# A change to a kernel

A Trainium2 kernel in raw Bass. Each change is traced through the code before it is run; then its result is given, and at the end why.

## The inputs

The reference program's inputs, by name, type and shape:

~~~text
L0_attn_x: float32 [4, 1024, 128]
L0_attn_slope_rate: float32 [8, 1, 1]
L0_attn_qkvu_w: float32 [512, 128]
L0_attn_qkvu_b: float32 [512]
L0_attn_out_w: float32 [128, 128]
L0_attn_out_b: float32 [128]
L0_attn_theta: float32 [8, 1, 16]
L0_ffn_wqkv: float32 [2, 128, 1536]
L0_ffn_q_scale: float32 [2, 64]
L0_ffn_k_scale: float32 [2, 64]
L0_ffn_wo: float32 [2, 512, 128]
L0_ffn_ln_g: float32 [2, 128]
L0_ffn_ln_b: float32 [2, 128]
L0_ffn_w1: float32 [2, 128, 682]
L0_ffn_b1: float32 [2, 682]
L0_ffn_w2: float32 [2, 341, 128]
L0_ffn_b2: float32 [2, 128]
L1_attn_wave_w: float32 [16, 128]
L1_attn_wave_b: float32 [16]
L1_attn_kernel_w: float32 [512, 128]
L1_attn_kernel_b: float32 [512]
L1_attn_out_w: float32 [128, 128]
L1_ffn_gate_w: float32 [128, 8]
L1_ffn_gate_b: float32 [8]
L1_ffn_w1: float32 [8, 128, 128]
L1_ffn_b1: float32 [8, 128]
L1_ffn_w2: float32 [8, 128, 128]
L1_ffn_b2: float32 [8, 128]
L1_ffn_w3: float32 [8, 128, 128]
L1_ffn_b3: float32 [8, 128]
~~~

## The kernel

This version passes the check below. Parts that the changes do not touch are left out, as marked.

~~~python
import math
from contextlib import ExitStack
import concourse.bass as bass
from concourse import mybir
F32 = mybir.dt.float32
BF16 = mybir.dt.bfloat16
I32 = mybir.dt.int32
U32 = mybir.dt.uint32
ALU = mybir.AluOpType
ACT = mybir.ActivationFunctionType
AXX = mybir.AxisListType.X
P = 128
B, N, D = 4, 1024, 128
T = N // P
BLK = 512
J = N // BLK
TB = BLK // P
LN_EPS = 1e-5
H, HD = 8, 16
G = 2
RMS_EPS = 1e-6
TWO_PI_HI, TWO_PI_MID, TWO_PI_LO = 6.28125, 0.0019350051879882812, 3.0199159819e-07
PI_IN = 3.1415925
ROUND = 12582912.0
LAYERS, HB, DH, WIN = 2, 8, 64, 64
INNER = HB * DH
PAIRS = HB // 2
HID = int(D * 4 * 2 / 3)
FB = -(-HID // P)
FW = [min(P, HID - P * i) for i in range(FB)]
HALF = P // 2
MASKED = -1e30
S, KS = 33, 64
CW = 2 * H + H * S
SC = 3
NCH = S // SC
CHUNKS = T * NCH
BCH = TB * NCH
GB = 6
LAG = 2
HALF_TABLE = 2 * NCH - 1
E_ = 8
EARLY = B - 1
def ap3(tensor_ap, dims):
    return bass.AP(tensor=tensor_ap.tensor, offset=tensor_ap.offset, ap=[tensor_ap.ap[0]] + [list(d) for d in dims])
def plan(steps):
    where, nxt, turns = {}, {}, {}
    for part_, b, what, *a in steps:
        for key, pool in KEYS[part_][what](*a):
            i = nxt.get(pool, 0)
            bank = pool[i % len(pool)]
            nxt[pool] = i + 1
            where[(b, *key)] = (bank, turns.get(bank, 0))
            turns[bank] = turns.get(bank, 0) + 1
    return where, turns
PROJ, SCORE, TURN, CB = ("pa", "pb"), ("sc",), ("ta", "tb"), ("c0", "c1")
FIRST_AT = (0.0, 27.61, 55.22, 82.83)
SECOND_AT = (0.0, 27.61, 55.22, 82.83)
TAIL_AT = 21.94
SECOND_LAYER = 9.0
OPENING_AT = (-10.02, -8.96, -8.18, -7.82, -7.49, -7.26, -7.09, -6.96, -6.78, -6.42, -6.24, -6.23, -5.49, -4.17, -3.83, -3.72, -3.41, -3.27, -3.2, -2.79, -2.78, -2.77, -2.76, -2.75, -2.49, -2.42, -2.27, -2.26, -2.25, -2.24, -2.23, -2.22, -2.19, -2.18, -2.13, -0.83)
DENSE_AT = ((5.59, 5.61, 5.89, 6.03, 6.23, 6.61), (9.33, 9.57, 9.81, 9.82, 10.54, 10.77), (14.63, 14.84, 15.16, 15.84, 16.08, 16.75, 17.15, 17.74), (18.22, 18.4, 18.45, 19.2, 19.51, 19.63, 20.16, 20.81))
HEAD_AT = ((17.93, 17.99, 18.0, 18.13, 18.14, 18.21, 19.38), (21.23, 21.24, 22.92, 23.7, 24.34, 25.36))
CHUNK = (0, 8, 9, 30, 45, 60, 75, 88)
CHUNK_AT = (19.61, 21.76, 23.16, 28.75, 33.26, 37.56, 41.27, 45.64)
SUM_LAG = 0.42
AT = {
# ... lines 68 to 71 left out
NORMS = (0, 1, 2, 3, 4, 6, 5, 7)
def norm_steps(m):
    return [("mean", m), ("var", m)]
def feed_forward_steps(l, j):
    return norm_steps(2 + 2 * l + j) + [("ff", l, j, f) for f in range(FB)] + [("down", l, j)]
def opening_steps():
    steps = [("zero",), ("xT",)] + [("kq", i) for i in range(2 * J * G)] + [("vu",), ("kt",), ("u",), ("KV",), ("E", 0), ("E", 1), ("heads", 0), ("E", 2), ("heads", 1)]
    steps += [("square", 0), ("E", 3), ("heads", 2), ("rms", 0), ("heads", 3), ("y", 0), ("square", 1), ("ao", 0), ("rms", 1), ("mean", 0), ("y", 1), ("var", 0), ("ao", 1)]
    return steps + [("mean", 1), ("shift", 0, 0), ("var", 1), ("shift", 0, 1)]
# ... lines 81 to 97 left out
def chunk_time(n):
    k = max(i for i in range(len(CHUNK) - 1) if n >= CHUNK[i])
    return CHUNK_AT[k] + (CHUNK_AT[k + 1] - CHUNK_AT[k]) * (n - CHUNK[k]) / (CHUNK[k + 1] - CHUNK[k])
def second_times():
    lag = {"acc": SUM_LAG, "cT": SUM_LAG + 0.05, "co": SUM_LAG + 0.1}
    out = []
    for j in range(J):
        out += list(zip(HEAD_AT[j], second_head(j)))
    out.append((HEAD_AT[0][-1], ("w", 0)))
    for what, *a in second_steps()[HEAD:]:
        if what not in ("x2t", "wk", "pos"):
            out.append((chunk_time(when(what, *a)) + lag.get(what, 0), (what, *a)))
    return out
def schedule(e):
    out = []
    for b in range(B):
        out += [(FIRST_AT[b] + time, ("first", b, *step)) for time, step in first_times(e)]
        out += [(SECOND_AT[b] + time, ("second", b, *step)) for time, step in second_times() if b < B - 1 or time < TAIL_AT]
    return [step for _, step in sorted(out, key=lambda x: x[0])] + tail_steps()
def when(what, *a):
    if what == "w":
        return NCH * (a[0] - 1) + NCH // 2
    return BCH * (a[0] + 1) - 1 if what in ("cT", "co") else a[0]
def second_head(j):
    return [("x2t", j)] + [("wk", t) for t in range(TB * j, TB * (j + 1))] + [("pos", j)]
def second_steps():
    steps = second_head(0) + [("w", 0)]
    for n in range(CHUNKS + LAG):
        if n < CHUNKS:
            steps.append(("g", n))
            if n % NCH == NCH // 2 and n // NCH + 1 < T:
                steps.append(("w", n // NCH + 1))
        if n >= LAG:
            steps.append(("acc", n - LAG))
            if (n - LAG + 1) % BCH == 0:
                j = (n - LAG) // BCH
                steps += [("cT", j), ("co", j)]
        if n == HALF_TABLE - GB:
            steps += second_head(1)
    return steps
HEAD = 2 + TB + 1
OUT_A = (T, T, T, TB)
POS, POS_IDX = 11, 8
CLEAR = 14
GATING_0 = (1, 3, 12)
GATING_AT = (16, 18, 22, 24, 30, 36, 50)
QE = E_ * EARLY * J
QL = QE + E_
QA = QL + E_
def expert_part(q):
    if q < QE:
        m, k = divmod(q, E_ * J)
        return k // J, m, k % J
    return (q - QE) % E_, EARLY, (q - QE) // E_
def gating_steps(m):
    return [("x3T", m, j) for j in range(J)] + [("lg", m, j) for j in range(J)] + [("soft", m), ("rank", m), ("iT", m)]
def moe_steps(q0, q1, stages):
    out = []
    for q in range(q0, q1 + max(stages.values())):
        for what, lag in stages.items():
            if q0 <= q - lag < q1:
                out.append((what, q - lag))
    return out
def merge(main, side):
    out, done = [], 0
    for i, step in enumerate(main):
        out.append(step)
        while done < len(side) and (done + 1) * len(main) <= (i + 1) * len(side):
            out.append(side[done])
            done += 1
    return out + side[done:]
# ... lines 169 to 196 left out
FIRST_KEYS = {
# ... lines 198 to 225 left out
SECOND_KEYS = {
    "x2t": lambda j: [(("x2t", j), ("c1",) if j else PROJ)],
    "wk": lambda t: [(("wk", t), ("c1",) if t >= TB else PROJ)],
    "pos": lambda j: [], "w": lambda t: [], "g": lambda n: [], "cT": lambda j: [],
    "acc": lambda n: [(("sum", n // BCH), ("c0",))] if n % BCH == 0 else [],
    "co": lambda j: [(("co", j), ("c1",))],
}
MOE_BANKS = ("pa", "pb", "ta", "tb")
FINAL = ("c0", "c1", "pa", "pb", "ta", "tb", "c0", "c1")
MOE_KEYS = {
# ... lines 236 to 241 left out
KEYS = {"first": FIRST_KEYS, "second": SECOND_KEYS, "moe": MOE_KEYS}
def build(nc, A):
    where, turns = plan(schedule("pe"))
    with ExitStack() as ctx:
        def sb(name, shape, dt=F32):
            return ctx.enter_context(nc.sbuf_tensor(name, shape, dt))
        psum = {n: ctx.enter_context(nc.psum_tensor(n, [P, BLK], F32)) for n in ("pa", "pb", "ta", "tb", "c0", "c1")}
        psum["sc"] = ctx.enter_context(nc.psum_tensor("sc", [P, 2, BLK], F32))
# ... lines 250 to 280 left out
        def col(i, rows=P):
            return cols[0:rows, i:i + 1]
# ... lines 283 to 294 left out
        SIZE_A, SIZE_C = 11264, 10144
# ... lines 296 to 298 left out
        def part(which, *shape):
            n = 1
            for s in shape:
                n *= s
            at = used[which]
            used[which] = at + n
            v = (pool_c if which == "c" else pool_a)[:, at:at + n]
            if len(shape) == 1:
                return v
            names = " ".join(f"d{i}" for i in range(len(shape)))
            return v.rearrange(f"p ({names}) -> p {names}", **{f"d{i}": s for i, s in enumerate(shape)})
# ... lines 310 to 316 left out
        KV = part("a", T, D)
# ... lines 318 to 326 left out
        PT = part("b", 2, PAIRS, 2, P)
# ... lines 328 to 336 left out
        rsum = sb("rsum", [P, 2, HB])
        rinv = sb("rinv", [P, 2, HB])
        wk = part("c", T, CW)
        sgt = part("c", 2, T, H)
        fp = part("c", 4, T)
        pos = part("c", T, S)
        lo = part("c", T, S)
        tmp = pos
        frac = part("c", T * S, 2)
        idx = sb("idx", [P, T, S], U32)
        wlh = part("c", 2, S, 2, H)
        gat = part("c", GB, SC, 2 * D)
        zc = part("c", TB, D)
        cT = part("c", BLK)
        bn = sb("bn", [P, T, 6])
        mv = sb("mv", [P, T, 2])
        rst = sb("rst", [P, 2, T])
        x3 = x2tok
        lgs = sb("lgs", [E_, B, 3])
        gates = pool_a[:, 4 * N:5 * N].rearrange("p (k m c) -> p k m c", k=4, m=B)
        cnt, ind = gates[:, 0], gates[:, 1]
        prT, wt = (gates[:, k].rearrange("p m (t e) -> p m t e", t=T) for k in (2, 3))
        fin = pool_c[:, 0:B * N].rearrange("p (t d) -> p t d", d=D)
        few = pool_c[:, B * N:B * N + 12 * B * T].rearrange("p (k c) -> p k c", c=B * T)
        fbn = few[:, 0:6, :].rearrange("p k c -> p (k c)").rearrange("p (t c) -> p t c", c=6)
        fmv = few[:, 6:8, :].rearrange("p k c -> p (k c)").rearrange("p (t c) -> p t c", c=2)
        frs, fnb, ftmp = few[:, 8:10, :], few[:, 10, :], few[:, 11, :]
        x3T = pool_a[:, 5 * N:9 * N].rearrange("p (m n) -> p m n", m=B)
        h1s = pool_a[:, 9 * N:10 * N].rearrange("p (a b) -> p a b", a=2)
        h2s = pool_a[:, 10 * N:11 * N].rearrange("p (a b) -> p a b", a=2)
        ys4 = prob.rearrange("p a r e k -> p a (r e k)").rearrange("p a (c k) -> p (a c) k", k=BLK)
        ys8 = pool_a[:, 0:4 * N].rearrange("p (a k) -> p a k", k=BLK)
        csy = csT.rearrange("p g (a k) -> p (g a) k", k=BLK)
        wq = wqkv.rearrange("p l c -> p (l c)")
        vm = vmix.rearrange("p a h d -> p (a h d)")
        def ys(q):
            if QE <= q < QL:
                return ys8[:, q - QE, :]
            return csy[:, (q - QL) % 4, :] if q >= QL + 4 else ys4[:, (q - QL if q >= QL else q) % 4, :]
        def indT(m, at, n):
            return (vm[0:E_] if m == EARLY else wq[0:E_, N * m:N * (m + 1)])[:, at:at + n]
        mw = rot.rearrange("p l t a w c -> p l (t a w c)").rearrange("p l (e i d) -> p (l e) i d", i=4, d=D)
        rk1 = lnc[:, 0, :].rearrange("p (t e f) -> p t e f", t=T, e=E_)
        rk2 = lnc[:, 1, :].rearrange("p (t e f) -> p t e f", t=T, e=E_)
        def lgS(m):
            return (x1, xb)[m % 2][0:E_, 1:1 + N]
        vacc = sb("vacc", [P, E_])
        ones = sb("ones", [P, 1])
        wsum = keyT.rearrange("p a b c d -> p (a b c d)").rearrange("p (e d) -> p e d", e=E_)
        v8 = lnq[0:E_, 0, 0:D]
        assert max(used["a"], used["b"]) <= SIZE_A and used["c"] <= SIZE_C, used
        posr = pool_c[:, 0:N]
        ang = pool_c[:, N:3 * N].rearrange("p (g n) -> p g n", g=G)
        kk = pool_c[:, 3 * N:5 * N].rearrange("p (g n) -> p g n", g=G)
        rbase = pool_c[:, 5 * N:7 * N].rearrange("p (t c) -> p t c", t=T)
        qkscale = pool_c[:, 7 * N:7 * N + 512].rearrange("p (l c) -> p l c", l=LAYERS)
        tri = pool_c[:, 8 * N:8 * N + P]
        tables = [nc.dram_tensor(f"rows_of_x2_{i}", (N + 1, 2 * D), F32, kind="Internal").ap() for i in range(2)]
        x3_dram = nc.dram_tensor("x3_of_all", (B * N, D), F32, kind="Internal").ap()
        PER = {
            "x_loaded": 16, "a_rot": 8, "a_scan": 16, "a_state": 2, "a_zero": 1, "a_att": 1, "a_square": 2, "a_rstd": 2, "a_y": 3,
            "a_ln_square": 2, "a_ln_rstd": 2, "a_ln_out": 2, "ln_square": 6, "ln_rstd": 6, "ln_out": 6,
            "b_shift": 8, "b_square": 32, "b_ss": 32, "b_rn": 32, "b_sin": 16, "b_qk": 16,
            "b_max": 16, "b_recip": 16, "b_mix0": 256, "b_mix1": 256, "b_newton": 48, "c_newton": 8, "f_shift": 9, "f_edge": 1, "f_hn": 4, "f_res": 2,
            "c_silu": 2, "c_act": 4, "c_pos": 2 * POS, "c_w": T, "c_table0": 48, "c_table1": 48, "c_prod": CHUNKS, "c_acc": CHUNKS - J,
            **{f"c_gather{i}": 16 * SC * -(-(CHUNKS - i) // GB) for i in range(GB)},
            "c_z": 2, "c_bn": 16, "c_rstd": 4, "c_x3": 8, "c_saved0": 16, "c_saved1": 16,
        }
        SEM = {n: ctx.enter_context(nc.semaphore(n)) for n in PER}
        MOE = {n: ctx.enter_context(nc.semaphore(f"d_{n}")) for n in ("x3", "max", "exp", "rank", "relu", "experts", "weighted", "sum")}
        filled = {n: ctx.enter_context(nc.semaphore(f"{n}_filled")) for n in psum}
        drained = {n: ctx.enter_context(nc.semaphore(f"{n}_drained")) for n in psum}
        loaded0 = ctx.enter_context(nc.semaphore("first_weights_loaded"))
        loaded = ctx.enter_context(nc.semaphore("weights_loaded"))
        setup = {n: ctx.enter_context(nc.semaphore(f"setup_{n}")) for n in ("dve", "act", "pool", "ready")}
        last = {n: ctx.enter_context(nc.semaphore(f"final_{n}")) for n in ("filled", "vacc", "turned", "v8", "bn", "rstd", "newton", "out_a", "out_v", "stored")}
        def reach(eng, sem, value):
            if not isinstance(value, int) or value > 0:
                eng.wait_ge(sem, value)
                if not isinstance(value, int) and eng in (nc.gpsimd, nc.sync):
                    apart(eng)
        def apart(eng):
            eng.nop(nofuse=True)
        def norm(name, m):
            return ("a_" if m < 2 else "") + "ln_" + name, NORMS.index(m) - (0 if m < 2 else 2)
        def wait_norm(eng, name, m, b):
            sem, n = norm(name, m)
            wait(eng, sem, b, n + 1)
        def wait(eng, name, b, n):
            reach(eng, SEM[name], b * PER[name] + n)
        def wait_filled(eng, key, b):
            if b < 0:
                return
            bank, n = where[(b, *key)]
            reach(eng, filled[bank], n + 1)
            return psum[bank]
        def wait_drained(eng, key, b):
            if b >= 0:
                bank, n = where[(b, *key)]
                reach(eng, drained[bank], n + 1)
        def wait_free(eng, key, b):
            bank, n = where[(b, *key)]
            reach(eng, drained[bank], n)
            return psum[bank]
        def full(key, b):
            return filled[where[(b, *key)][0]]
        def empty(key, b):
            return drained[where[(b, *key)][0]]
        def moe_filled(eng, *key):
            return wait_filled(eng, key, B)
        def moe_drained(eng, *key):
            wait_drained(eng, key, B)
        def moe_free(eng, *key):
            return wait_free(eng, key, B)
        def moe_full(*key):
            return full(key, B)
        def moe_empty(*key):
            return empty(key, B)
        def run(eng, first, second, moe, order="pe"):
            for part_, b, *s in schedule(order):
                if part_ == "first":
                    first(b, *s)
                elif part_ == "second":
                    second(b, *s)
                else:
                    moe(*s)
        def chunk_added(eng, b, n):
            if n % BCH == BCH - 1:
                wait_filled(eng, ("sum", n // BCH), b)
            else:
                wait(eng, "c_acc", b, n + 1 - n // BCH)
        def attention_half(eng, b, j):
            if j:
                return wait_filled(eng, ("att",), b)[:, j, :]
            wait(eng, "a_att", b, 1)
            return psum["sc"][:, 0, :]
        def gel(l, j, f):
            return (lnc, lnq)[f % 2][:, (2 + 2 * l + j) % 2, :]
# ... lines 475 to 477 left out
        def at_start(b):
            return isinstance(b, int) and b == 0
        block = ctx.enter_context(nc.Block())
        @block.sync
        def _(sp):
            sp.wait_ge(setup["ready"], 1)
            def first(b, what, *a):
                if what == "xT" and not at_start(b):
                    wait(sp, "a_y", b - 1, 3)
                    sp.dma_start(xtok[:], A["batch"](A["x"], b)).then_inc(SEM["x_loaded"], 16)
                elif what == "v":
                    l, n = a
                    wait_drained(sp, ("vp", l, n), b)
                    i = T * l + n
                    for rows, at in ((slice(0, HALF), i % 3), (slice(HALF, P), (i + 1) % 3)):
                        sp.dma_start(vmix[rows, at], vring[rows, n % 2]).then_inc(SEM[f"b_mix{n % 2}"], 16)
            def second(b, what, *a):
                if what == "x2t":
                    j, = a
                    wait_drained(sp, ("x2t", j), b)
                    table = tables[b % 2]
                    if b > 1:
                        wait(sp, "c_prod", b - 1, 0)
                    landed, half = SEM[f"c_table{j}"], x2tok[:, TB * j:TB * (j + 1), :]
                    rows = table[:, D:2 * D]
                    sp.dma_start(table[1 + BLK * j:1 + BLK * (j + 1), 0:D].rearrange("(t p) d -> p t d", p=P), half).then_inc(landed, 16)
                    sp.dma_start(rows[BLK * j:BLK * (j + 1)].rearrange("(t p) d -> p t d", p=P), half).then_inc(landed, 16)
                    if j == 0:
                        sp.dma_start(table[0:1, 0:D], x2tok[0:1, 0, :]).then_inc(landed, 16)
                    else:
                        sp.dma_start(rows[N:N + 1], x2tok[P - 1:P, T - 1, :]).then_inc(landed, 16)
                elif what == "co":
                    j, = a
                    wait(sp, "c_x3", b, TB * (j + 1))
                    sp.dma_start(A["batch"](A["flat"](x3_dram), b)[:, TB * j:TB * (j + 1), :], x3[:, TB * j:TB * (j + 1), :]).then_inc(SEM[f"c_saved{j}"], 16)
            def load_x3(m):
                for j in range(J):
                    sp.wait_ge(SEM[f"c_saved{j}"], 16 * (m + 1))
                if m:
                    moe_filled(sp, "x3T", m - 1, J - 1)
                else:
                    wait(sp, "a_y", B - 1, 3)
                sp.dma_start(xtok[:], A["batch"](x3_dram, m)).then_inc(MOE["x3"], 16)
            def moe(what, *a):
                if what == "load":
                    load_x3(0)
                    wait(sp, "b_qk", B - 1, LAYERS * T)
                    for e in range(E_):
                        sp.dma_start(mw[:, e, 0:3, :], A["experts"][e]).then_inc(MOE["experts"], 16)
                        sp.dma_start(mw[:, e, 3, :], A["everywhere"](A["b3"], D * e, D)).then_inc(MOE["experts"], 16)
                elif what == "x3T" and a[1] == J - 1 and a[0] + 1 < EARLY:
                    load_x3(a[0] + 1)
            for dst, src in weight_loads[:n_first]:
                sp.dma_start(dst, src).then_inc(loaded0, 16)
            sp.dma_start(xtok[:], A["batch"](A["x"], 0)).then_inc(SEM["x_loaded"], 16)
            for dst, src in weight_loads[n_first:]:
                sp.dma_start(dst, src).then_inc(loaded, 16)
            run(sp, first, second, moe)
            for i in range(B * J):
                g, j = divmod(i, J)
                sp.wait_ge(last["out_a"], sum(OUT_A[:g]) + (OUT_A[g] if j else TB))
                if j:
                    sp.wait_ge(last["out_v"], T * (g + 1) - sum(OUT_A[:g + 1]))
                sp.dma_start(A["outv"](i), fin[:, TB * i:TB * (i + 1), :]).then_inc(last["stored"], 16)
            for j in range(J):
                sp.wait_ge(SEM[f"c_saved{j}"], 16 * B)
            sp.wait_ge(last["stored"], 16 * B * J)
        @block.gpsimd
        def _(pool):
            pool.sem_inc(setup["ready"], 1)
            nc.gpsimd.memset(x1[:, 0:1], 0.0)
            nc.gpsimd.memset(xb[:, 0:1], 0.0)
            nc.gpsimd.memset(xm[:, 0:1], 0.0)
            nc.gpsimd.memset(keyT[:], 0.0)
            nc.gpsimd.memset(none[:], 0.0)
            nc.gpsimd.memset(vmix[:], 0.0)
            nc.gpsimd.memset(vacc[:], 0.0)
            nc.gpsimd.memset(ones[:], 1.0)
            nc.gpsimd.memset(meanw[:], 1.0 / D).then_inc(setup["pool"], 1)
            pool.wait_ge(setup["pool"], 1)
            def first(b, what, *a):
                if what in ("S", "O"):
                    wait_filled(pool, (what, *a), b)
            def gather(b, n):
                if n == 0:
                    wait(pool, "c_table0", b, 48)
                if n % BCH == 0:
                    wait(pool, "c_pos", b, POS * (n // BCH) + POS_IDX)
                if n == HALF_TABLE:
                    wait(pool, "c_table1", b, 48)
                if n >= GB:
                    chunk_added(pool, b, n - GB)
                else:
                    chunk_added(pool, b - 1, CHUNKS - 1 - (CHUNKS - 1 - n) % GB)
                prev, of = (n - 1, b) if n else (CHUNKS - 1, b - 1)
                if of >= 0:
                    wait(pool, f"c_gather{prev % GB}", of, 16 * SC * (prev // GB + 1))
                t, c = divmod(n, NCH)
                for s in range(SC):
                    pool.indirect_dma_start(
                        gat[:, n % GB, s, :], None, tables[b % 2],
                        bass.IndirectOffsetOnAxis(ap=idx[:, t, SC * c + s:SC * c + s + 1], axis=0),
                    ).then_inc(SEM[f"c_gather{n % GB}"], 16)
            def second(b, what, *a):
                if what == "pos" and a[0] == 0:
                    for n in range(GB - 1):
                        gather(b, n)
                elif what == "g":
                    n = a[0] + GB - 1
                    if n < CHUNKS:
                        gather(b, n)
            def moe(what, *a):
                pass
            run(pool, first, second, moe)
        @block.scalar
        def _(act):
            act.wait_ge(setup["ready"], 1)
            act.wait_ge(loaded0, 16 * n_first)
            def angles():
                act.wait_ge(setup["dve"], 8)
                for g in range(G):
                    nc.scalar.activation(csT[:, g, :], ang[:, g, :], ACT.Sin).then_inc(setup["act"], 1)
            def decays():
                act.wait_ge(loaded, 16 * n_loads)
                for h in range(H):
                    nc.scalar.activation(emask[:, h % 4, h // 4, :], tri, ACT.Exp, scale=slope[:, h:h + 1])
                nc.scalar.activation(es[:], slope_c[:], ACT.Exp).then_inc(setup["act"], 1)
            def log_exp():
                nc.scalar.preload_act_table_set("natural_log_exp_and_others")
            def copy_out(key, dst, b, view=None):
                src = wait_filled(act, key, b)
                nc.scalar.copy(dst, src[:, :] if view is None else view(src)).then_inc(empty(key, b), 1)
            def tiles(n):
                return lambda s: s[:, :].rearrange("p (a b) -> p a b", a=n)
            def first(b, what, *a):
                if what == "xT":
                    for j in range(J):
                        if j == 0:
                            wait_drained(act, ("ao", J - 1), b - 1)
                        copy_out(("xT", j), xin[:, BLK * j:BLK * (j + 1)], b)
                elif what == "kq":
                    i, = a
                    src = wait_filled(act, ("kq", i), b)
                    wait(act, "b_qk", b - 1, LAYERS * T)
                    wait(act, "a_rot", b, i - 3)
                    nc.scalar.activation(silu4[:, i % 4, :], src[:, :], ACT.Silu, bias=kqb[:, i // 4, i % 2:i % 2 + 1]).then_inc(empty(("kq", i), b), 1)
                    if at_start(b) and i == 3:
                        angles()
                elif what == "kt":
                    log_exp()
                    if at_start(b):
                        decays()
                    wait(act, "a_rot", b, 8)
                    for p in range(T // 2):
                        copy_out(("kt", p), silu4[:, p, :], b)
                elif what == "u":
                    for j in range(J):
                        src = wait_filled(act, ("u", j), b)
                        wait_drained(act, ("xT", J - 1), b)
                        nc.scalar.activation(uT[:, BLK * j:BLK * (j + 1)], src[:, :], ACT.Identity, bias=col(UB)).then_inc(empty(("u", j), b), 1)
                elif what == "square":
                    j, = a
                    att = attention_half(act, b, j)
                    wait_norm(act, "out", NORMS[-1], b - 1)
                    nc.scalar.activation(lnq[:, j, :], att, ACT.Square).then_inc(SEM["a_square"], 1)
                elif what == "rms":
                    j, = a
                    src = wait_filled(act, ("rms", j), b)
# ... lines 646 to 711 left out
            def second(b, what, *a):
                if what == "x2t":
                    j, = a
                    wait(act, f"c_saved{j}", b, 0)
                    copy_out(("x2t", j), x2tok[:, TB * j:TB * (j + 1), :], b, tiles(TB))
                elif what == "pos":
                    j, = a
                    ts = slice(TB * j, TB * (j + 1))
                    wait_drained(act, ("wk", TB * (j + 1) - 1), b)
                    wait(act, "c_pos", b - 1, POS * (j + 1))
                    nc.scalar.activation(wk[:, ts], wk[:, ts], ACT.Silu).then_inc(SEM["c_silu"], 1)
                    wait(act, "c_silu", b, j + 1)
                    nc.scalar.activation(sgt[:, 0, ts], wk[:, ts, 0:H], ACT.Sigmoid).then_inc(SEM["c_act"], 1)
                    nc.scalar.activation(sgt[:, 1, ts], wk[:, ts, H:2 * H], ACT.Tanh).then_inc(SEM["c_act"], 1)
                    log_exp()
                elif what == "cT":
                    copy_out(("sum", a[0]), cT[:, :], b)
                elif what == "co":
                    j, = a
                    src = wait_filled(act, ("co", j), b)
                    nc.scalar.activation(zc[:], src[:, :].rearrange("p (a b) -> p a b", a=TB), ACT.Silu).then_inc(empty(("co", j), b), 1)
                    log_exp()
                    token_rstd(SEM["c_rstd"], lambda: wait(act, "c_bn", b, T * (j + 1)), lambda: wait(act, "c_rstd", b, 2 * j + 1), TB * j)
# ... lines 735 to 766 left out
            def token_rstd(sem, stats, logs, at):
                ts = slice(at, at + TB)
                stats()
                nc.scalar.activation(rst[:, 0, ts], mv[:, ts, 1], ACT.Ln, bias=col(EPS)).then_inc(sem, 1)
                logs()
                nc.scalar.activation(rst[:, 1, ts], rst[:, 0, ts], ACT.Exp, scale=-0.5).then_inc(sem, 1)
# ... lines 773 to 785 left out
        def _(dve):
            V = nc.vector
# ... lines 788 to 803 left out
            def shift(dst, src, j, sem):
                V.tensor_copy(dst[0:64], src[0:64, 1 + BLK * j:1 + BLK * (j + 1)]).then_inc(SEM[sem], 1)
                V.tensor_copy(dst[64:P], src[64:P, BLK * j:BLK * (j + 1)]).then_inc(SEM[sem], 1)
            def block_of(x, j):
                return x[:, 1 + BLK * j:1 + BLK * (j + 1)]
            def polish(r, x, t, sem, done):
                V.scalar_tensor_tensor(t, x, -0.5, r, ALU.mult, ALU.mult).then_inc(sem, 1)
                done(1)
                V.tensor_tensor(t, t, r, ALU.mult).then_inc(sem, 1)
                done(2)
                V.scalar_tensor_tensor(r, t, 1.5, r, ALU.add, ALU.mult).then_inc(sem, 1)
                done(3)
# ... lines 816 to 934 left out
                    i = T * l + t
                    wait(dve, "b_square", b, 2 * i + 2)
                    V.tensor_reduce(ssq[:, t % 2, 0, :], sq[:, :, :].rearrange("p w (h d) -> p (w h) d", h=HB), AXX, ALU.add).then_inc(SEM["b_ss"], 1)
                    wait(dve, "b_ss", b, 2 * i + 1)
                    V.tensor_scalar(ssq[:, t % 2, 0, :], ssq[:, t % 2, 0, :], 1e-24, None, ALU.max).then_inc(SEM["b_ss"], 1)
                elif what == "rn":
                    normalize(b, *a)
                elif what == "rot":
                    rotate(b, *a)
                elif what == "S":
                    l, n = a
                    sc = wait_filled(dve, ("S", l, n), b)
                    V.tensor_reduce(nmax[:, n % 2], sc[:, :, :].rearrange("p e (r k) -> p e r k", r=PAIRS), AXX, ALU.max,
                                    negate=True).then_inc(SEM["b_max"], 1)
                elif what == "R":
                    l, n = a
                    wait_drained(dve, ("S", l, n), b)
                    V.reciprocal(rinv[:, n % 2], rsum[:, n % 2]).then_inc(SEM["b_recip"], 1)
                elif what == "O":
                    l, n = a
                    if l + n:
                        wait_filled(dve, ("oT", *divmod(T * l + n - 1, T)), b)
                    wait(dve, "b_recip", b, T * l + n + 1)
                    src = wait_filled(dve, ("O", l, n), b)
                    V.tensor_tensor(otok.rearrange("p (h d) -> p h d", h=HB), src[:, :].rearrange("p (h d) -> p h d", h=HB),
                                    ap3(rinv[:, n % 2, :], [[1, HB], [0, DH]]), ALU.mult).then_inc(empty(("O", l, n), b), 1)
                elif what == "wo":
                    l, j = a
                    src = wait_filled(dve, ("wo", l, j), b)
                    V.tensor_tensor(block_of(xm, j), src[:, :], block_of((x1, xb)[l], j), ALU.add).then_inc(empty(("wo", l, j), b), 1)
                elif what == "ff":
                    l, j, f = a
                    w, key = FW[f], ("up", l, j, f)
                    src = wait_filled(dve, key, b)
                    wait_drained(dve, ("gate", l, j, f), b)
                    V.scalar_tensor_tensor(up[0:w, f, :], src[0:w, :], col(BA + FB * l + f, w), gel(l, j, f)[0:w],
                                           ALU.add, ALU.mult).then_inc(empty(key, b), 1)
                elif what == "down":
                    l, j = a
                    key = ("down", l, j)
                    src = wait_filled(dve, key, b)
                    dst = block_of(xb, j)
                    V.scalar_tensor_tensor(dst, src[:, :], col(B2 + l), block_of(xm, j), ALU.add, ALU.add).then_inc(empty(key, b), 1)
                    if l == LAYERS - 1:
                        wait_drained(dve, key, b)
                        V.tensor_tensor(dst, dst, block_of(x1, j), ALU.add).then_inc(SEM["f_res"], 1)
            def normalize(b, l, t):
                i = T * l + t
                wait(dve, "b_rn", b, 2 * i + 2)
                polish(ssq[:, t % 2, 1, :], ssq[:, t % 2, 0, :], newt[:, 0:16], SEM["b_newton"], lambda k: wait(dve, "b_newton", b, 3 * i + k))
                for w, key in enumerate((("qp", l, t), ("kp", l, t))):
                    src = wait_filled(dve, key, b)
                    V.tensor_tensor(qn[:, t % 2, w, :].rearrange("p (h d) -> p h d", h=HB), src[:, :].rearrange("p (h d) -> p h d", h=HB),
                                    ap3(ssq[:, t % 2, 1, HB * w:HB * (w + 1)], [[1, HB], [0, DH]]), ALU.mult).then_inc(empty(key, b), 1)
            def rotate(b, l, t):
                i = T * l + t
                wait_drained(dve, ("kp", l, t), b)
                if i:
                    wait_filled(dve, ("kT", *divmod(i - 1, T)), b)
                own = qn[:, t % 2]
                V.tensor_tensor(r2.rearrange("p w h (s d) -> p w h s d", s=2), bass.AP(tensor=own.tensor, offset=own.offset + 32, ap=[own.ap[0], [INNER, 2], [DH, HB], [-32, 2], [1, 32]]),
                                ap3(rot[:, l, t, 1, 0, :], [[DH, 2], [0, HB], [32, 2], [1, 32]]), ALU.mult).then_inc(SEM["b_sin"], 1)
                wait(dve, "b_sin", b, i + 1)
                V.tensor_tensor(own.rearrange("p w (h d) -> p w h d", h=HB), own.rearrange("p w (h d) -> p w h d", h=HB),
                                ap3(rot[:, l, t, 0, 0, :], [[DH, 2], [0, HB], [1, DH]]), ALU.mult).then_inc(SEM["b_qk"], 1)
            def token_polish(at, sem, done):
                ts = slice(at, at + TB)
                V.tensor_scalar(rst[:, 0, ts], mv[:, ts, 1], LN_EPS, None, ALU.add).then_inc(sem, 1)
                done(1)
                polish(rst[:, 1, ts], rst[:, 0, ts], newt[:, 0:TB], sem, lambda k: done(1 + k))
            def second(b, what, *a):
                if what == "wk":
                    t, = a
                    wait(dve, "c_w", b - 1, t + 1)
                    src = wait_filled(dve, ("wk", t), b)
                    V.tensor_tensor(wk[:, t, :], src[:, 0:CW], cb[:], ALU.add).then_inc(empty(("wk", t), b), 1)
                elif what == "pos":
                    positions(b, *a)
                elif what == "w":
                    t, = a
                    wait(dve, "c_pos", b, POS * (t // TB + 1))
                    wait(dve, "c_prod", b - (t < 2), NCH * (t - 1 + (T if t < 2 else 0)))
                    for c in range(2):
                        ins = V.tensor_tensor(
                            wlh[:, t % 2, :, c, :], ap3(wk[:, t, 2 * H:], [[1, S], [S, H]]),
                            ap3(frac[:, S * t:, c], [[2, S], [0, H]]), ALU.mult)
                    ins.then_inc(SEM["c_w"], 1)
                elif what == "g":
                    n, = a
                    t, c = divmod(n, NCH)
                    if c == 0:
                        wait(dve, "c_w", b, t + 1)
                    wait(dve, f"c_gather{n % GB}", b, 16 * SC * (n // GB + 1))
                    g4 = gat[:, n % GB].rearrange("p s (c h d) -> p (s c) h d", c=2, h=H)
                    wv = ap3(wlh[:, t % 2, SC * c, 0, :], [[H, 2 * SC], [1, H], [0, HD]])
                    V.tensor_tensor(g4, g4, wv, ALU.mult).then_inc(SEM["c_prod"], 1)
                elif what == "co":
                    j, = a
                    wait_drained(dve, ("co", j), b)
                    V.tensor_tensor(zc[:], zc[:], x2tok[:, TB * j:TB * (j + 1), :], ALU.add).then_inc(SEM["c_z"], 1)
                    wait(dve, "c_z", b, j + 1)
                    for t in range(TB * j, TB * (j + 1)):
                        V.bn_stats(bn[:, t, :], zc[:, t % TB, :]).then_inc(SEM["c_bn"], 1)
                    wait(dve, "c_bn", b, T * j + TB)
                    apart(dve)
                    for t in range(TB * j, TB * (j + 1)):
                        V.bn_aggr(mv[:, t, :], bn[:, t, :]).then_inc(SEM["c_bn"], 1)
                    wait(dve, "c_rstd", b, 2 * j + 2)
                    token_polish(TB * j, SEM["c_newton"], lambda k: wait(dve, "c_newton", b, 4 * j + k))
                    wait(dve, f"c_table{j}", b, 48)
                    for t in range(TB * j, TB * (j + 1)):
                        V.tensor_scalar(x3[:, t, :], zc[:, t % TB, :], mv[:, t, 0:1], rst[:, 1, t:t + 1], ALU.subtract, ALU.mult).then_inc(SEM["c_x3"], 1)
            def moe(what, *a):
                if what == "soft":
                    m, = a
                    moe_drained(dve, "lg", m, J - 1)
                    V.tensor_reduce(lgs[:, m, 0:1], lgS(m), AXX, ALU.max, negate=True).then_inc(MOE["max"], 1)
                    dve.wait_ge(MOE["exp"], m + 1)
                    V.reciprocal(lgs[:, m, 2:3], lgs[:, m, 1:2]).then_inc(MOE["max"], 1)
                    dve.wait_ge(MOE["max"], 3 * m + 2)
                    V.tensor_scalar(lgS(m), lgS(m), lgs[:, m, 2:3], None, ALU.mult).then_inc(MOE["max"], 1)
                    src = moe_filled(dve, "pT", m)
                    V.tensor_copy(prT[:, m], src[:, 0:T * E_].rearrange("p (t e) -> p t e", t=T)).then_inc(moe_empty("pT", m), 1)
                elif what == "rank":
                    ranks(*a)
                elif what == "wa":
                    i, = a
                    dve.wait_ge(MOE["rank"], 7 * B)
                    dve.wait_ge(MOE["relu"], QL)
                    for e in range(E_):
                        weigh(E_ * i + e, QE + e, i, E_ * (i - 1) + e)
                elif what == "ws":
                    q, = a
                    dve.wait_ge(MOE["relu"], q + 1)
                    for i in range(TB):
                        n = E_ * TB + TB * (q - QL) + i
                        weigh(n, q, i, n - 1 if i else E_ * (TB - 1) + q - QL)
                elif what == "y":
                    q, = a
                    src = moe_filled(dve, "y", q)
                    V.tensor_tensor(ys(q).rearrange("p (t c) -> p t c", t=TB), src[:, :].rearrange("p (t c) -> p t c", t=TB),
                                    ap3(mw[:, expert_part(q)[0], 3, :], [[0, TB], [1, D]]), ALU.add).then_inc(moe_empty("y", q), 1)
            def weigh(n, q, i, last_of):
                e, m, j = expert_part(q)
                y, w = ys(q)[:, P * i:P * (i + 1)], wt[:, m, TB * j + i, e:e + 1]
                if last_of < 0:
                    ins = V.tensor_scalar(wsum[:, e, :], y, w, None, ALU.mult)
                else:
                    dve.wait_ge(MOE["weighted"], last_of + 1)
                    ins = V.scalar_tensor_tensor(wsum[:, e, :], y, w, wsum[:, e, :], ALU.mult, ALU.add)
                ins.then_inc(MOE["weighted"], 1)
            def positions(b, j):
                ts = slice(TB * j, TB * (j + 1))
                p4, l4, f4 = pos[:, ts], lo[:, ts], frac.rearrange("p (t s) c -> p t s c", t=T)[:, ts]
                wait(dve, "c_act", b, 2 * (j + 1))
                wait(dve, "c_w", b - 1, TB * (j + 1))
                def step(i, ins):
                    ins.then_inc(SEM["c_pos"], 1)
                    wait(dve, "c_pos", b, POS * j + i)
                def spread(k):
                    return ap3(fp[:, k, ts], [[1, TB], [0, S]])
                step(1, V.tensor_reduce(fp[:, 0:2, ts], sgt[:, 0:2, ts], AXX, ALU.add))
                step(2, V.tensor_scalar(fp[:, 2, ts], fp[:, 0, ts], 15.0 / H, 1.0, ALU.mult, ALU.add))
                step(3, V.scalar_tensor_tensor(fp[:, 3, ts], fp[:, 1, ts], 16.0 / H, base[:, ts], ALU.mult, ALU.add))
                step(4, V.tensor_tensor(p4, ap3(sidx[:], [[0, TB], [1, S]]), spread(2), ALU.mult))
                step(5, V.tensor_tensor(p4, p4, spread(3), ALU.add))
                step(6, V.tensor_scalar(p4, p4, 0.0, N - 1.0, ALU.max, ALU.min))
                step(7, V.tensor_scalar(l4, p4, 0.5, ROUND, ALU.subtract, ALU.add))
                wait(dve, f"c_gather{(BCH * (j + 1) - 1) % GB}", b - 1, 16 * SC * ((BCH * (j + 1) - 1) // GB + 1))
                step(POS_IDX, V.tensor_scalar(idx[:, ts], l4, ROUND, 1.0, ALU.subtract, ALU.add))
                step(9, V.scalar_tensor_tensor(f4[:, :, :, 1], l4, ROUND, p4, ALU.subtract, ALU.subtract))
                step(10, V.tensor_scalar(f4[:, :, :, 0], f4[:, :, :, 1], 1.0, None, ALU.add))
                V.tensor_scalar(f4[:, :, :, 1], f4[:, :, :, 1], -1.0, None, ALU.mult).then_inc(SEM["c_pos"], 1)
            def ranks(m):
                other = ap3(prT[:, m], [[E_, T], [0, E_], [1, E_]])
                own = ap3(prT[:, m], [[E_, T], [1, E_], [0, E_]])
                moe_drained(dve, "pT", m)
                def step(i, ins):
                    ins.then_inc(MOE["rank"], 1)
                    dve.wait_ge(MOE["rank"], 7 * m + i)
                step(1, V.tensor_tensor(rk1, other, own, ALU.is_gt))
                step(2, V.tensor_tensor(rk2, other, own, ALU.is_equal))
                step(3, V.tensor_tensor(rk2, rk2, ap3(ties[:], [[0, T], [E_, E_], [1, E_]]), ALU.mult))
                step(4, V.tensor_tensor(rk1, rk1, rk2, ALU.add))
                step(5, V.tensor_reduce(cnt[:, m], rk1.rearrange("p t e f -> p (t e) f"), AXX, ALU.add))
                step(6, V.tensor_scalar(ind[:, m], cnt[:, m], 1.5, None, ALU.is_lt))
                V.tensor_tensor(wt[:, m], ind[:, m].rearrange("p (t e) -> p t e", t=T), prT[:, m], ALU.mult).then_inc(MOE["rank"], 1)
            run(dve, first, second, moe, "dve")
            dve.wait_ge(MOE["sum"], 1)
            V.tensor_copy(vacc[:], psum["sc"][:, 0, 0:E_]).then_inc(last["vacc"], 1)
            dve.wait_ge(last["turned"], 1)
            V.tensor_copy(v8[:], psum["sc"][0:E_, 1, 0:D]).then_inc(last["v8"], 1)
            def final_bank(i):
                return psum[FINAL[i // TB]][:, P * (i % TB):P * (i % TB + 1)]
            def final_stats(g):
                dve.wait_ge(last["filled"], g + 1)
                for i in range(T * g, T * (g + 1)):
                    V.bn_stats(fbn[:, i, :], final_bank(i)).then_inc(last["bn"], 1)
                dve.wait_ge(last["bn"], 2 * T * g + T)
                for i in range(T * g, T * (g + 1)):
                    V.bn_aggr(fmv[:, i, :], fbn[:, i, :]).then_inc(last["bn"], 1)
            def final_norm(g):
                ts = slice(T * g, T * (g + 1))
                dve.wait_ge(last["rstd"], 2 * g + 2)
                V.tensor_scalar(frs[:, 0, ts], fmv[:, ts, 1], LN_EPS, None, ALU.add).then_inc(last["newton"], 1)
                dve.wait_ge(last["newton"], 5 * g + 1)
                polish(frs[:, 1, ts], frs[:, 0, ts], ftmp[:, ts], last["newton"], lambda k: dve.wait_ge(last["newton"], 5 * g + 1 + k))
                V.scalar_tensor_tensor(fnb[:, ts], fmv[:, ts, 0], -1.0, frs[:, 1, ts], ALU.mult, ALU.mult).then_inc(last["newton"], 1)
                for i in range(T * g + OUT_A[g], T * (g + 1)):
                    V.tensor_scalar(fin[:, i, :], final_bank(i), fmv[:, i, 0:1], frs[:, 1, i:i + 1], ALU.subtract, ALU.mult).then_inc(last["out_v"], 1)
            for g in range(B):
                final_stats(g)
                if g:
                    final_norm(g - 1)
            final_norm(B - 1)
        @block.tensor
        def _(pe):
            pe.wait_ge(setup["ready"], 1)
            pe.wait_ge(loaded0, 16 * n_first)
            pe.wait_ge(setup["pool"], 1)
            pe.wait_ge(setup["dve"], 1)
            PE = nc.tensor
            mm = PE.matmul
            def turn_tiles(out, src, n=TB):
                for i in range(n):
                    ins = PE.transpose(out[:, P * i:P * (i + 1)], src(i), ident[:])
                return ins
            def first(b, what, *a):
                if what == "xT":
                    wait(pe, "x_loaded", b, 16)
                    for j in range(J):
                        out = wait_free(pe, ("xT", j), b)
                        turn_tiles(out, lambda i: xtok[:, TB * j + i, :]).then_inc(full(("xT", j), b), 1)
                elif what == "kq":
# ... lines 1169 to 1337 left out
            def block_of(x, j):
                return x[:, 1 + BLK * j:1 + BLK * (j + 1)]
# ... lines 1340 to 1353 left out
            def second(b, what, *a):
                if what == "x2t":
                    j, = a
                    wait_norm(pe, "out", 6 + j, b)
                    out = wait_free(pe, ("x2t", j), b)
                    turn_tiles(out, lambda i: x2[:, BLK * j + P * i:BLK * j + P * (i + 1)]).then_inc(full(("x2t", j), b), 1)
                elif what == "wk":
                    t, = a
                    out = wait_free(pe, ("wk", t), b)
                    mm(out[:, 0:CW], x2[:, P * t:P * (t + 1)], wc[:], start=True, stop=True).then_inc(full(("wk", t), b), 1)
                elif what == "acc":
                    n, = a
                    j, i = divmod(n, BCH)
                    if i == 0:
                        wait_free(pe, ("sum", j), b)
                    out = psum[where[(b, "sum", j)][0]]
                    wait(pe, "c_prod", b, n + 1)
                    c = P * (i // NCH)
                    parts = [gat[:, n % GB, s, D * h:D * (h + 1)] for s in range(SC) for h in range(2)]
                    for k, x in enumerate(parts):
                        ins = mm(out[:, c:c + P], x, ident[:], start=(i == 0 and k == 0),
                                 stop=(i == BCH - 1 and k == len(parts) - 1), is_transpose=True, skip_group_check=True)
                    ins.then_inc(SEM["c_acc"] if i < BCH - 1 else full(("sum", j), b), 1)
                elif what == "co":
                    j, = a
                    wait_drained(pe, ("sum", j), b)
                    apart(pe)
                    out = wait_free(pe, ("co", j), b)
                    for i in range(TB):
                        ins = mm(out[:, P * i:P * (i + 1)], cT[:, P * i:P * (i + 1)], ow2[:], start=True, stop=True)
                    ins.then_inc(full(("co", j), b), 1)
# ... lines 1385 to 1449 left out
            def final_tiles(g):
                return [(psum[FINAL[2 * g + j]][:, P * i:P * (i + 1)], BLK * j + P * i) for j in range(J) for i in range(TB)]
            def final_rows(g):
                for out, at in final_tiles(g):
                    PE.matmul(out, x3T[:, g, at:at + P], ident[:], start=(at % BLK == 0), stop=False, is_transpose=True, skip_group_check=True)
            def final_sums(g):
                for out, at in final_tiles(g):
                    ins = mm(out, indT(g, at, P), v8[:], start=False, stop=(at % BLK == BLK - P), skip_group_check=True)
                ins.then_inc(last["filled"], 1)
# ... lines 1459 to 1476 left out
def kernel(**inputs):
# ... lines 1478 to 1493 left out
    def pad(a, n, axis):
        width = [(0, 0)] * a.ndim
        width[axis] = (0, n - a.shape[axis])
        return np.pad(a, width)
# ... lines 1498 to 1511 left out
    phase = np.tile(np.repeat(np.array([np.pi / 2, 0.0], np.float32), HD), 4).reshape(P, 1)
# ... lines 1513 to 1551 left out
    for name, a in host.items():
        arrays[f"in_{name}"] = a
        dram[name] = nc.dram_tensor(f"in_{name}", a.shape, mybir.dt.from_np(a.dtype), kind="ExternalInput").ap()
    out = nc.dram_tensor("out", (B, N, D), F32, kind="ExternalOutput").ap()
    def everywhere(row, n):
        return bass.AP(tensor=row.tensor, offset=row.offset, ap=[[0, P], [1, n]])
# ... lines 1558 to 1572 left out
    def batch_of(t, b):
        rows_ = t[b * N:(b + 1) * N] if isinstance(b, int) else t[bass.ds(b * N, N)]
        return rows_.rearrange("(t p) d -> p t d", p=P)
    A = {"x": dram["x"].rearrange("b n d -> (b n) d"), "loads": loads, "batch": batch_of, "flat": lambda t: t,
# ... lines 1577 to 1583 left out
~~~

## The check

Each version is built for the chip and then run in the instruction-level simulator with its race detector on. The run must end, and the outputs must be finite and agree with the reference within bounds. A version can fail by a data race, a semaphore race, a deadlock, NaN or inf, wrong values, a read of memory that it has not written, or a refusal by the build. The simulator fills memory that was never written with NaN and refuses most reads of bytes that still belong to an earlier tile.

## Change 1, to the kernel above

~~~diff
--- before.py
+++ after.py
@@ -399,7 +399,8 @@
             "b_shift": 8, "b_square": 32, "b_ss": 32, "b_rn": 32, "b_sin": 16, "b_qk": 16,
             "b_max": 16, "b_recip": 16, "b_mix0": 256, "b_mix1": 256, "b_newton": 48, "c_newton": 8, "f_shift": 9, "f_edge": 1, "f_hn": 4, "f_res": 2,
             "c_silu": 2, "c_act": 4, "c_pos": 2 * POS, "c_w": T, "c_table0": 48, "c_table1": 48, "c_prod": CHUNKS, "c_acc": CHUNKS - J,
-            **{f"c_gather{i}": 16 * SC * -(-(CHUNKS - i) // GB) for i in range(GB)},
+            **{f"c_gather{i}": 16 * (SC - 1) * -(-(CHUNKS - i) // GB) for i in range(GB)},
+            **{f"c_third{i}": 16 * -(-(CHUNKS - i) // GB) for i in range(GB)},
             "c_z": 2, "c_bn": 16, "c_rstd": 4, "c_x3": 8, "c_saved0": 16, "c_saved1": 16,
         }
         SEM = {n: ctx.enter_context(nc.semaphore(n)) for n in PER}
@@ -571,13 +572,13 @@
                     chunk_added(pool, b - 1, CHUNKS - 1 - (CHUNKS - 1 - n) % GB)
                 prev, of = (n - 1, b) if n else (CHUNKS - 1, b - 1)
                 if of >= 0:
-                    wait(pool, f"c_gather{prev % GB}", of, 16 * SC * (prev // GB + 1))
+                    wait(pool, f"c_gather{prev % GB}", of, 16 * (SC - 1) * (prev // GB + 1))
                 t, c = divmod(n, NCH)
                 for s in range(SC):
                     pool.indirect_dma_start(
                         gat[:, n % GB, s, :], None, tables[b % 2],
                         bass.IndirectOffsetOnAxis(ap=idx[:, t, SC * c + s:SC * c + s + 1], axis=0),
-                    ).then_inc(SEM[f"c_gather{n % GB}"], 16)
+                    ).then_inc(SEM[f"c_{'third' if s == SC - 1 else 'gather'}{n % GB}"], 16)
             def second(b, what, *a):
                 if what == "pos" and a[0] == 0:
                     for n in range(GB - 1):
@@ -997,6 +998,9 @@
                 wait(dve, "b_sin", b, i + 1)
                 V.tensor_tensor(own.rearrange("p w (h d) -> p w h d", h=HB), own.rearrange("p w (h d) -> p w h d", h=HB),
                                 ap3(rot[:, l, t, 0, 0, :], [[DH, 2], [0, HB], [1, DH]]), ALU.mult).then_inc(SEM["b_qk"], 1)
+            def landed(b, n):
+                wait(dve, f"c_gather{n % GB}", b, 16 * (SC - 1) * (n // GB + 1))
+                wait(dve, f"c_third{n % GB}", b, 16 * (n // GB + 1))
             def token_polish(at, sem, done):
                 ts = slice(at, at + TB)
                 V.tensor_scalar(rst[:, 0, ts], mv[:, ts, 1], LN_EPS, None, ALU.add).then_inc(sem, 1)
@@ -1024,7 +1028,7 @@
                     t, c = divmod(n, NCH)
                     if c == 0:
                         wait(dve, "c_w", b, t + 1)
-                    wait(dve, f"c_gather{n % GB}", b, 16 * SC * (n // GB + 1))
+                    landed(b, n)
                     g4 = gat[:, n % GB].rearrange("p s (c h d) -> p (s c) h d", c=2, h=H)
                     wv = ap3(wlh[:, t % 2, SC * c, 0, :], [[H, 2 * SC], [1, H], [0, HD]])
                     V.tensor_tensor(g4, g4, wv, ALU.mult).then_inc(SEM["c_prod"], 1)
@@ -1100,7 +1104,7 @@
                 step(5, V.tensor_tensor(p4, p4, spread(3), ALU.add))
                 step(6, V.tensor_scalar(p4, p4, 0.0, N - 1.0, ALU.max, ALU.min))
                 step(7, V.tensor_scalar(l4, p4, 0.5, ROUND, ALU.subtract, ALU.add))
-                wait(dve, f"c_gather{(BCH * (j + 1) - 1) % GB}", b - 1, 16 * SC * ((BCH * (j + 1) - 1) // GB + 1))
+                landed(b - 1, BCH * (j + 1) - 1)
                 step(POS_IDX, V.tensor_scalar(idx[:, ts], l4, ROUND, 1.0, ALU.subtract, ALU.add))
                 step(9, V.scalar_tensor_tensor(f4[:, :, :, 1], l4, ROUND, p4, ALU.subtract, ALU.subtract))
                 step(10, V.tensor_scalar(f4[:, :, :, 0], f4[:, :, :, 1], 1.0, None, ALU.add))
~~~

### Trace

1. Hunks in order.
 - `PER`: `c_gather{i}` now counts `16 * (SC - 1)` per chunk, and six new names `c_third{i}` count 16 per chunk.
 - `gather`: the wait on the previous chunk falls from 48 to 32 per chunk. The DMA with `s == 2` now increments `c_third{n % GB}`; `s` of 0 and 1 keep `c_gather`.
 - New DVE helper `landed(b, n)` waits on both semaphores.
 - DVE step `g` calls `landed(b, n)`.
 - `positions` calls `landed(b - 1, BCH * (j + 1) - 1)` before the write of `idx`.
 - Buffers involved: `gat`, `idx`, the DRAM `tables`. No shape or bank changes.

2. Totals. CHUNKS = 8*11 = 88 and GB = 6. Slots 0 to 3 take 15 chunks each (ceil of 88/6, 87/6, 86/6, 85/6), slots 4 and 5 take 14.
 - `c_gather0..3` = 32*15 = 480 per batch, `c_gather4..5` = 448. `c_third0..3` = 240, `c_third4..5` = 224.
 - Increments: two DMAs of 16 per chunk on `c_gather`, one of 16 on `c_third`. Both match `PER`, so batch offsets stay aligned.

3. DVE waits by hand.
 - n=0, b=0: `c_gather0` >= 32, `c_third0` >= 16.
 - n=43, b=1: slot 1, 43//6 = 7, so `c_gather1` >= 480+256 and `c_third1` >= 240+128.
 - n=87, b=3: slot 3, 87//6 = 14, so `c_gather3` >= 1440+480 = 1920 and `c_third3` >= 720+240 = 960. These equal the totals after four batches, so each wait is reachable.
 - For b = -1 in `positions`: j=0 gives -480+256 and -240+128, both negative; j=1 gives exactly 0 for both. `reach` skips values not above 0.

4. Pool's wait by hand. Gather n=1 waits `c_gather0` >= 32, reached by the two DMAs of chunk 0. Gather n=0 of b=1 uses prev=87, of=0: `c_gather3` >= 480, the batch total. No wait asks for more than the issued DMAs provide, and the awaited DMAs come earlier on Pool's own queue, so no cycle is added.

5. Question: can chunk n+6's increments on `c_third` meet the wait meant for chunk n, since Pool never waits on `c_third`? The Trainium skill's DMA page warns that two in-flight DMAs sharing a semaphore can satisfy an earlier count by partial completions.
 - Gather n+6 first runs `chunk_added(pool, b, n)`. That is met by `c_acc`, or `filled` of the sum bank, which PE increments on chunk n's last transpose.
 - PE reaches it after `wait(pe, "c_prod", b, n + 1)`, and DVE raises `c_prod` on the multiply that follows `landed(b, n)`.
 - So chunk n's third has given its full 16 and been waited for before chunk n+6's third is issued.
 - Across batches, n=0 uses 87 - 87%6 = 84, slot 0; n=3 uses 87 - 84%6 = 87, slot 3; n=5 uses 87 - 82%6 = 83, slot 5. Each is the previous user of that slot, and that slot's third closes the same way.

6. The two DMAs that share `c_gather`. Both are issued together and every reader waits for both: 32, then 64, and so on. No wait sits at 16, so neither DMA can stand in for the other. The next pair on that semaphore comes behind the chain of step 5.

7. Question: may `gat[:, n % GB, 2, :]` be overwritten or read too early, now that several thirds can be in flight? Different chunks of one batch within six use different slots. The DVE multiply covers all three `s` and follows both waits. The reuse of a slot follows PE's last read of it by `chunk_added`. The bytes of the third are written by its DMA before the multiply reads them.

8. Question: is `idx` rewritten while an old third still reads it? Formerly the chain on Pool made the wait on chunk 43 or 87 cover every earlier gather. Now `landed(b - 1, 43)` itself covers chunk 43 wholly and the first two DMAs of earlier chunks; thirds of 0 to 42 are not in that chain.
 - DVE's own earlier waits cover them. `("g", n)` steps of batch b-1 call `landed(b - 1, n)` for every n.
 - Order on DVE: `schedule` places `pos 0` of batch b at SECOND_AT[b] + 18.21, which is 27.61 + 18.21 = 45.82 relative to batch b-1.
 - Chunk 87 of b-1 sits at 41.27 + 4.37*12/13 = 45.30. It comes before 45.82, so all 88 `g` steps of b-1 precede `pos 0` of b in DVE's stream. `pos 1`, at 25.36 or in the tail for the last batch, is later still.
 - Batch 3: `pos 0` at 101.04, chunk 87 of batch 2 at 100.52. `time < TAIL_AT` trims only batch 3.
 - Hence 88 waits on `c_third` have passed on DVE before the `POS_IDX` write. The suspected loss of ordering is made up by `landed` in `g`.

9. The wait of `positions(b, 1)` on slot 3 asks for `c_third3` >= 240*b while gathers of batch b may already add to `c_third3`. The count 240*b was established and observed by DVE at chunk 87 of b-1, before batch b could add anything, so no new increment is needed to satisfy it. The wait of `positions(b, 0)` comes before gather 0 of batch b, which needs `c_pos` at POS_IDX.

10. DRAM tables. The write for batch b into `tables[b % 2]` follows `wait(sp, "c_prod", b - 1, 0)`, meaning 88*(b-1) products: every chunk of batch b-2 multiplied, each after its third landed. The half-table waits on `c_table0` and `c_table1` in `gather` are untouched, and gathers below 21 did not wait for the second half's writes before the change either; the rows they address are unaltered.

11. Later users of `pool_c`, such as `fin` over `gat`, are partly in left-out lines. What they can wait on, PE's sums or DVE's products, already includes the thirds through step 5.

12. Resources and names. Six semaphores raise the `PER` set from 51 to 57; with MOE 8, filled 7, drained 7, loaded 2, setup 4 and last 10 the total is 95, against 256 in the hardware. `landed` is defined in the DVE body before `run(dve, ...)` and is distinct from the local `landed` in the sync block. The f-string uses single quotes inside double quotes, which is legal, and yields `c_third0` to `c_third5`, all in `SEM`.

13. Outstanding DMAs on Pool rise: an unfinished third per earlier chunk, bounded at six slots by `chunk_added`. Each gather moves 128 rows of 1024 bytes. The skill's debugging page warns about too many descriptors for the 16 KiB per partition carveout, but a handful of 128-row gathers is a few thousand descriptors at most, against two rings of 16 partitions times 16 KiB at 16 bytes each, 16384 entries per ring.

14. Weighing. No count mismatches, no cycle, and no unwaited read was found. The riskiest access is the DVE write of `idx[:, ts]` against earlier thirds' reads; it is closed by `landed(b, n)` in every `g` step of the prior batch, at 45.30 before 45.82. The forecast is that the version passes, with remaining doubt in the unseen tail.

Verdict before the run: it passes the check (chance of passing: 88 in 100).

### Result

The version passed the check. It also gave the right result on a Trainium2 chip.

## Why change 1 passed

A near version failed with a semaphore race:

~~~text
SemaphoreRace: Pool (I-445) waits for semaphore $139 c_gather0 >= 32, which can be met by Pool (I-436) (incremented it to 16), Pool (I-439) (incremented it to 32) and also by Pool (I-439) (incremented it to 32), Pool (I-442) (incremented it to 48): on hardware the wait may pass after either.
~~~

From that version to this one:

~~~diff
--- before.py
+++ after.py
@@ -400,5 +400,6 @@
             "b_max": 16, "b_recip": 16, "b_mix0": 256, "b_mix1": 256, "b_newton": 48, "c_newton": 8, "f_shift": 9, "f_edge": 1, "f_hn": 4, "f_res": 2,
             "c_silu": 2, "c_act": 4, "c_pos": 2 * POS, "c_w": T, "c_table0": 48, "c_table1": 48, "c_prod": CHUNKS, "c_acc": CHUNKS - J,
-            **{f"c_gather{i}": 16 * SC * -(-(CHUNKS - i) // GB) for i in range(GB)},
+            **{f"c_gather{i}": 16 * (SC - 1) * -(-(CHUNKS - i) // GB) for i in range(GB)},
+            **{f"c_third{i}": 16 * -(-(CHUNKS - i) // GB) for i in range(GB)},
             "c_z": 2, "c_bn": 16, "c_rstd": 4, "c_x3": 8, "c_saved0": 16, "c_saved1": 16,
         }
@@ -572,5 +573,5 @@
                 prev, of = (n - 1, b) if n else (CHUNKS - 1, b - 1)
                 if of >= 0:
-                    wait(pool, f"c_gather{prev % GB}", of, 16 * (SC * (prev // GB) + SC - 1))
+                    wait(pool, f"c_gather{prev % GB}", of, 16 * (SC - 1) * (prev // GB + 1))
                 t, c = divmod(n, NCH)
                 for s in range(SC):
@@ -578,5 +579,5 @@
                         gat[:, n % GB, s, :], None, tables[b % 2],
                         bass.IndirectOffsetOnAxis(ap=idx[:, t, SC * c + s:SC * c + s + 1], axis=0),
-                    ).then_inc(SEM[f"c_gather{n % GB}"], 16)
+                    ).then_inc(SEM[f"c_{'third' if s == SC - 1 else 'gather'}{n % GB}"], 16)
             def second(b, what, *a):
                 if what == "pos" and a[0] == 0:
@@ -998,4 +999,7 @@
                 V.tensor_tensor(own.rearrange("p w (h d) -> p w h d", h=HB), own.rearrange("p w (h d) -> p w h d", h=HB),
                                 ap3(rot[:, l, t, 0, 0, :], [[DH, 2], [0, HB], [1, DH]]), ALU.mult).then_inc(SEM["b_qk"], 1)
+            def landed(b, n):
+                wait(dve, f"c_gather{n % GB}", b, 16 * (SC - 1) * (n // GB + 1))
+                wait(dve, f"c_third{n % GB}", b, 16 * (n // GB + 1))
             def token_polish(at, sem, done):
                 ts = slice(at, at + TB)
@@ -1025,5 +1029,5 @@
                     if c == 0:
                         wait(dve, "c_w", b, t + 1)
-                    wait(dve, f"c_gather{n % GB}", b, 16 * SC * (n // GB + 1))
+                    landed(b, n)
                     g4 = gat[:, n % GB].rearrange("p s (c h d) -> p (s c) h d", c=2, h=H)
                     wv = ap3(wlh[:, t % 2, SC * c, 0, :], [[H, 2 * SC], [1, H], [0, HD]])
@@ -1101,5 +1105,5 @@
                 step(6, V.tensor_scalar(p4, p4, 0.0, N - 1.0, ALU.max, ALU.min))
                 step(7, V.tensor_scalar(l4, p4, 0.5, ROUND, ALU.subtract, ALU.add))
-                wait(dve, f"c_gather{(BCH * (j + 1) - 1) % GB}", b - 1, 16 * SC * ((BCH * (j + 1) - 1) // GB + 1))
+                landed(b - 1, BCH * (j + 1) - 1)
                 step(POS_IDX, V.tensor_scalar(idx[:, ts], l4, ROUND, 1.0, ALU.subtract, ALU.add))
                 step(9, V.scalar_tensor_tensor(f4[:, :, :, 1], l4, ROUND, p4, ALU.subtract, ALU.subtract))
~~~

The change lets Pool issue the next chunk while one gather of the previous chunk may still be in flight. It could most easily have broken at Pool's lowered count.

The near version kept all three gathers on `c_gather{n % GB}` and waited for `16 * (SC * (prev // GB) + SC - 1)`, which is 32 for chunk 0. Its message says I-445's wait on `c_gather0 >= 32` can be met by I-436 and I-439, or by I-439 and I-442. So 32 did not say which two of the three transfers had landed. The DMA skill page gives the same rule: transfers in flight on one semaphore fill each other's counts, and a later DMA's writes are not ordered after an earlier one's.

Here `c_{'third' if s == SC - 1 else 'gather'}{n % GB}` leaves exactly two increments of 16 per chunk on `c_gather`. `16 * (SC - 1) * (prev // GB + 1)` asks for all of them, so only one set can meet it.

The third is awaited by `landed(b, n)` before the multiply. `chunk_added` keeps the next use of a slot, on either semaphore, behind that multiply. `idx` is also safe: chunk 87's `g` (45.30) precedes the next batch's `pos` 0 (45.82) in DVE's order, so every third that reads the old `idx` has been awaited by then.

The trace in hindsight. The forecast was right. Step 6 decided it: no wait sits at 16, so neither DMA of the pair can stand in for the other; step 5 closes the reuse of `c_third`.

Step 8 is false in "thirds of 0 to 42 are not in that chain". Gather 43 is issued after `chunk_added(pool, b, 37)`, and that follows the products of chunks 0 to 37, so their thirds are in the chain. Those of 38 to 42 are also awaited by the separate `landed` waits in `g`. The conclusion stands.

The recounted 1920, 960, 45.30, 45.82 and 95 semaphores agree. Step 11 is false in "`fin` over `gat`". The printed `part("c", ...)` sizes add up to exactly `SIZE_C` (10144), so `gat` begins at column 4512 of `pool_c`, while `fin` ends at 4096 and `few` at 4480; neither touches `gat`. The rest of step 11 rested partly on left-out lines and step 13 on a guess about ring capacity; the pass in the simulator and the right result on a chip settle both for these runs only.

To carry over. When a wait is lowered so that one of several DMAs on a semaphore may stay in flight, check that the awaited DMAs have a semaphore to themselves, unless every increment that the wait does not count is ordered after the counted ones or after the wait, and that the one left out is waited for before its bytes, its indices or its slot are used again.
